# A change to a kernel

A Trainium2 kernel in raw Bass. Each change is traced through the code before it is run; then its result is given, and at the end why.

## The kernel

This version passes the check below. Parts that the changes do not touch are left out, as marked.

~~~python
from contextlib import ExitStack
import concourse.bass as bass
from concourse import mybir
ALU = mybir.AluOpType
ACT = mybir.ActivationFunctionType
AX_X = mybir.AxisListType.X
AX_XY = mybir.AxisListType.XY
F32 = mybir.dt.float32
F32R = mybir.dt.float32r
I32 = mybir.dt.int32
P = 128
B = 512
F = 39
D = 16
H = 128
TB = P // D
TILES = B // TB
QT = 4
QB = QT * TB
QN = QT * P
QUADS = TILES // QT
SHIFTS = (F + 1) // 2
SPC = 3
CHUNKS = -(-SHIFTS // SPC)
REP = SPC * F
XROWS = REP + CHUNKS - 1
FPG = P // QB
GATHERS = -(-F // FPG)
DG = 4
DI = D // DG
SIZES = [4, 4, 4, 4, 4, 4, 4, 4, 3, 4]
FIRST = [sum(SIZES[:g]) for g in range(len(SIZES))]
GROUPS = len(SIZES)
YBANKS = 5
KIND = "AADAADAADA"
DVE_GROUPS = [g for g in range(GROUPS) if KIND[g] == "D"]
ACT_GROUPS = [g for g in range(GROUPS) if KIND[g] == "A"]
DVE_STEPS = sum(SIZES[g] for g in DVE_GROUPS)
DVE_DONE = {g: sum(SIZES[x] for x in DVE_GROUPS if x <= g) for g in DVE_GROUPS}
ACT_STEPS = len(ACT_GROUPS)
SLOT = [4, 0, 6, 2, 8, 11, 13]
ADDED = [(0, 1), (2, 3)]
EARLY = slice(4, 10)
EARLY_FIRST = slice(0, 10)
LATE = [slice(10, 16), slice(11, 17)]
ACCS = [10, 16]
BIASED = 15
PAIRS = 17
REDUCTIONS = 2
MULTIPLIED_IN = {(0, 0): [2], (0, 1): [3], (1, 0): [4], (1, 1): [5], (2, 0): [6]}
MULTIPLIED_AHEAD = {(3, 1): [0, 1]}
GATHERED_IN = {(0, 1): range(0, 2), (1, 1): range(2, 4), (2, 1): range(4, 8), (3, 0): range(8, 9),
               (3, 1): range(9, GATHERS)}
REPEATED_IN = (1, 1)
TURNED_AFTER, KEPT_AFTER = (2, 4), (2, 6)
THIRD_TURNED_AFTER, THIRD_KEPT_AFTER = (2, 9), (3, 0)
SUMMED_AFTER = {(0, 2): 0, (0, 5): 1, (0, 8): 2, (1, 1): 3, (1, 8): 4, (2, 8): 5, (3, 2): 6}
SECOND_SUMMED_AFTER = {(1, 9): 0, (2, 1): 1, (2, 3): 2, (2, 5): 3, (2, 7): 4, (3, 0): 5, (3, 2): 6}
FIRST_SUMMED_AFTER = {2: [0], 3: [1], 4: [2], 5: [3], 6: [4], 7: [5, 6]}
SECOND_REGROUPED_AFTER, SECOND_TURNED_AFTER, SECOND_KEPT_AFTER = 3, 7, 7
SUM_D_AFTER = 6
MLP_AFTER = {(0, 3): (0, 0), (1, 3): (1, 0), (2, 3): (0, 1), (3, 3): (1, 1)}
TURNS = ([("w2", g) for g in range(GROUPS)] + [("w1", g) for g in range(4)] + [("w0", 0), ("w0", 1)]
         + [("w1", g) for g in range(4, GROUPS)] + [("dense", 0)])
SPLIT_TURNS = [n for n, (what, g) in enumerate(TURNS) if what == "w1"]
W0_PARTS = 3
W2_PARTS = GROUPS // 2
SYM = F + CHUNKS - 1
def wait(engine, semaphore, value):
    if value > 0:
        engine.wait_ge(semaphore, value)
def gather_rows(g):
    return QB * min(FPG, F - FPG * g)
def laid_through(q):
    return 16 * FPG * DG * (q - 1)
def chunk_rows(c):
    return F * sum(c + CHUNKS * a < SHIFTS for a in range(SPC))
def build(nc, dense_ctx, ids, bases, table, W_top1, b_top1, W_top2, b_top2, W_top3, W0, b0, W1, b1, W2, b2, out):
    K1 = W_top1.shape[0]
    M1 = W_top1.shape[1]
    M2 = W_top2.shape[1]
    C = dense_ctx.shape[1]
    MC1, MC2 = M1 // P, M2 // P
    w2t_dram = nc.dram_tensor("w2t_dram", (P, F * H), F32, kind="Internal").ap()
    with ExitStack() as ctx:
        def sb(name, shape, dt=F32):
            return ctx.enter_context(nc.sbuf_tensor(name, shape, dt))
        def sem(name):
            return ctx.enter_context(nc.semaphore(name))
        ps_y = ctx.enter_context(nc.psum_tensor("ps_y", [P, YBANKS, 512], F32))
        ps_x1 = ctx.enter_context(nc.psum_tensor("ps_x1", [P, 512], F32))
        ps_tr = ctx.enter_context(nc.psum_tensor("ps_tr", [P, 512], F32))
        ps_g = ctx.enter_context(nc.psum_tensor("ps_g", [P, 512], F32))
        ps_h1 = [ps_tr[:], ps_x1[:], ps_y[:, 0, :], ps_y[:, 1, :]]
        ps_r3 = ps_y[:, 2, :]
        ps_h2 = [ps_y[:, 3, :], ps_y[:, 4, :]]
        ps_out = ps_g[0:1, :]
        w1_hi = sb("w1_hi", [P, F * H], F32R)
        w1_lo = sb("w1_lo", [P, F * H], F32R)
        w0t = sb("w0t", [P, CHUNKS, H])
        g_all = sb("g_all", [P, F + 1, B])
        room = sb("room", [P, (CHUNKS + 3) * QN])
        bz = room[:, 0:CHUNKS * QN].rearrange("p (c n) -> p c n", n=QN)
        xa = room[:, CHUNKS * QN:(CHUNKS + 1) * QN]
        x0 = room[:, (CHUNKS + 1) * QN:(CHUNKS + 3) * QN].rearrange("p (a n) -> p a n", n=QN)
        w2t = room[:, 0:F * H]
        ids_all = sb("ids_all", [P, QUADS * GATHERS], I32)
        base = sb("base", [P, GATHERS], I32)
        index = sb("index", [P, 2, GATHERS], I32)
# ... lines 110 to 112 left out
        ident = sb("ident", [P, P])
        mask = sb("mask", [P, TB])
        x1_hi = sb("x1_hi", [P, 2, QN], F32R)
        x1_lo = sb("x1_lo", [P, 2, QN], F32R)
        xt = sb("xt", [P, 2, QT, F])
        bd = sb("bd", [P, 2, QT, F + 1, TB])
        prod = sb("prod", [P, PAIRS, H, 2])
        x2 = sb("x2", [P, 2, H])
        r1 = sb("r1", [P, B])
        dense_t = sb("dense_t", [C, B])
# ... lines 123 to 134 left out
        wt1 = emb_room[:].rearrange("p (c m) -> p c m", m=M1)
        flat_g = g_all[:].rearrange("p j b -> p (j b)")
        w1_in = flat_g[:, 0:F * H]
        w2_in = flat_g[:, F * H:2 * F * H]
        w2_out = flat_g[:, 2 * F * H:3 * F * H]
        w0_in = flat_g[:, 3 * F * H + B:3 * F * H + B + F * F]
        dense_at = 3 * F * H + B + F * F
        dense_in = flat_g[:, dense_at:dense_at + B // P * C].rearrange("p (c d) -> p c d", d=C)
# ... lines 143 to 150 left out
        w1_ld = [sem(f"w1_ld_{g}") for g in range(GROUPS)]
        w2_ld = [sem(f"w2_ld_{n}") for n in range(W2_PARTS)]
# ... lines 153 to 164 left out
        prep_tr, prep_act, prep_dve = sem("prep_tr"), sem("prep_act"), sem("prep_dve")
        w2_saved = sem("w2_saved")
        laid_out = sem("laid_out")
        emb_made = sem("emb_made")
        emb_turned, x0_made = sem("emb_turned"), sem("x0_made")
# ... lines 170 to 173 left out
        z_made, z_used = sem("z_made"), sem("z_used")
        x1_hi_made, x1_lo_made = sem("x1_hi_made"), sem("x1_lo_made")
        xt_turned, xt_made, bd_made = sem("xt_turned"), sem("xt_made"), sem("bd_made")
        y_made = sem("y_made")
        dve_step, act_step, pool_step = sem("dve_step"), sem("act_step"), sem("pool_step")
        reduced = sem("reduced")
        g_summed, g_kept = sem("g_summed"), sem("g_kept")
        late_w2, late_mlp = sem("late_w2"), sem("late_mlp")
        r1_made = sem("r1_made")
        r1_done, r3_summed, r3_made = sem("r1_done"), sem("r3_summed"), sem("r3_made")
        h1_summed, h1_made = sem("h1_summed"), sem("h1_made")
        h2_summed, h2_made = sem("h2_summed"), sem("h2_made")
        y_summed, y_out, stored = sem("y_summed"), sem("y_out"), sem("stored")
        block = ctx.enter_context(nc.Block())
        def share_rest(queue, a):
            at = -CHUNKS * a % F
            queue.dma_start(xa[F * a:F * (a + 1), P:], x0[at:at + F, 0, P:]).then_inc(first_shared, 16)
        def cut_rest(queue, c):
            n = chunk_rows(c)
            queue.dma_start(bz[0:n, c, P:], x0[c:c + n, 0, P:]).then_inc(first_window[c], 16)
        def regroup(copy, q, f):
            n = len(range(f, F, FPG))
            for e in range(DG):
                ins = copy(packed[QB * e:QB * (e + 1), f:F:FPG, :],
                           rows[QB * f:QB * (f + 1), q, 0:n, DI * e:DI * (e + 1)])
            return ins
        @block.sync
        def _(sp):
            def lay_out(q):
                wait(sp, gathered[q % 2], 16 * GATHERS * (q // 2 + 1))
                wait(sp, emb_turned, q)
                for f in range(FPG):
                    n = len(range(f, F, FPG))
                    src = rows[QB * f:QB * (f + 1), q % 2, 0:n, :]
                    for e in range(DG):
                        sp.dma_start(packed[QB * e:QB * (e + 1), f:F:FPG, :],
                                     src[:, :, DI * e:DI * (e + 1)]).then_inc(laid_out, 16)
            def share_rows(q, landed):
                wait(sp, z_made, CHUNKS * q)
                for a in range(SPC):
                    at = -CHUNKS * a % F
                    sp.dma_start(xa[F * a:F * (a + 1), :], x0[at:at + F, q % 2, :]).then_inc(landed, 16)
            def cut_window(q, c, landed):
                wait(sp, z_used, CHUNKS * (q - 1) + c + 1)
                n = chunk_rows(c)
                sp.dma_start(bz[0:n, c, :], x0[c:c + n, q % 2, :]).then_inc(landed, 16)
            sp.dma_start(ids_all[:], ids).then_inc(ids_ld, 16)
            sp.dma_start(dense_in, dense_ctx.rearrange("(c p) d -> p c d", p=P)).then_inc(dense_ld, 16)
            for dst, src in ((b0_col[:], b0), (b2_col[:], b2)):
                sp.dma_start(dst, src.rearrange("(c p) -> p c", p=P),
                             allow_slow_non_contiguous=True).then_inc(small_ld, 16)
            sp.dma_start(b1_row[:], b1.rearrange("(a h) -> a h", a=1).broadcast_to([P, H])).then_inc(small_ld, 16)
            for n in range(W2_PARTS):
                cols = slice(FIRST[2 * n] * H, (FIRST[2 * n + 1] + SIZES[2 * n + 1]) * H)
                sp.dma_start(w2_in[:, cols], W2[:, cols]).then_inc(w2_ld[n], 16)
            for g in range(GROUPS):
                cols = slice(FIRST[g] * H, (FIRST[g] + SIZES[g]) * H)
                sp.dma_start(w1_in[:, cols], W1[:, cols]).then_inc(w1_ld[g], 16)
            sp.wait_ge(x0_made, 1)
            for a in range(SPC):
                share_rest(sp, a)
            for c in range(1, CHUNKS, 2):
                cut_rest(sp, c)
            sp.wait_ge(prep_act, len(TURNS))
            sp.dma_start(w2t_dram, w2_out).then_inc(w2_saved, 16)
            for q in range(1, QUADS):
                sp.wait_ge(x0_made, q + 1)
                share_rows(q, shared[q % 2])
                for c in range(1, CHUNKS):
                    cut_window(q, c, cut[q % 2])
                if q + 1 < QUADS:
                    lay_out(q + 1)
                if q == 2:
                    for dst, src in ((bt1[:], b_top1), (bt2[:], b_top2)):
                        sp.dma_start(dst, src.rearrange("(c p) -> p c", p=P),
                                     allow_slow_non_contiguous=True).then_inc(late_mlp, 16)
                    sp.dma_start(wt3[:], W_top3.rearrange("(c p) a -> p (c a)", p=P),
                                 allow_slow_non_contiguous=True).then_inc(late_mlp, 16)
            sp.wait_ge(emb_turned, QUADS)
            sp.dma_start(wt1[:, 0:K1 // P, :],
                         W_top1[0:K1 // P * P, :].rearrange("(c p) m -> p c m", p=P)).then_inc(late_mlp, 16)
            sp.dma_start(wt1[0:C, K1 // P, :], W_top1[K1 // P * P:K1, :]).then_inc(late_mlp, 16)
            sp.dma_start(wt2[:], W_top2.rearrange("(c p) m -> p c m", p=P)).then_inc(late_mlp, 16)
            sp.wait_ge(w2_saved, 16)
            sp.wait_ge(z_used, CHUNKS * QUADS)
            sp.wait_ge(xt_turned, QUADS)
            sp.dma_start(w2t, w2t_dram).then_inc(late_w2, 16)
            sp.wait_ge(y_out, 1)
            sp.dma_start(out.rearrange("b a -> a b"), y_row[0:1, :]).then_inc(stored, 16)
            sp.wait_ge(stored, 16)
        @block.gpsimd
        def _(pool):
            def make_index(q):
                wait(pool, laid_out, laid_through(q - 2) if q > 3 else 0)
                if q == 2:
                    pool.wait_ge(regrouped_dve, 1)
# ... lines 270 to 276 left out
            def gather(q, g):
                n = gather_rows(g)
                pool.indirect_dma_start(
                    out=rows[0:n, q % 2, g, :], out_offset=None, in_=table,
                    in_offset=bass.IndirectOffsetOnAxis(ap=index[0:n, q % 2, g:g + 1], axis=0),
                ).then_inc(gathered[q % 2], 16)
            def repeat_rows(q):
                if q == 1:
                    pool.wait_ge(regrouped_pool, 1)
                    pool.wait_ge(regrouped_act, 2)
                else:
                    pool.wait_ge(laid_out, laid_through(q))
                n, last = F * DI, (XROWS - REP) * DI
                nc.gpsimd.tensor_copy(emb_room[:, n:SPC * n].rearrange("p (r n) -> p r n", n=n),
                                      emb_room[:, None, 0:n].broadcast_to([P, SPC - 1, n]))
                nc.gpsimd.tensor_copy(emb_room[:, SPC * n:SPC * n + last], emb_room[:, 0:last]).then_inc(emb_made, 1)
            def multiply(q, c):
                if c == 0:
                    wait(pool, shared[q % 2], 16 * SPC * ((q + 1) // 2))
                    wait(pool, z_used, CHUNKS * (q - 1) + 1)
                if c == 1:
                    wait(pool, cut[q % 2], 16 * (CHUNKS - 1) * ((q + 1) // 2))
                r = chunk_rows(c)
                window = bz[0:r, c, :] if c else x0[0:r, q % 2, :]
                nc.gpsimd.tensor_tensor(bz[0:r, c, :], window, xa[0:r, :], ALU.mult).then_inc(z_made, 1)
            def add_groups(T, n):
                a, b = ADDED[n]
                wait(pool, act_step, ACT_STEPS * T + b + 1)
                nc.gpsimd.tensor_tensor(prod[:, SLOT[a]:SLOT[a] + 2], prod[:, SLOT[a]:SLOT[a] + 2],
                                        prod[:, SLOT[b]:SLOT[b] + 2], ALU.add).then_inc(pool_step, 1)
# ... lines 307 to 353 left out
        def _(act):
            act.dma_start(base[:], bases).then_inc(ids_ld, 16)
            part = F * F // W0_PARTS
            for n in range(W0_PARTS):
                cols = slice(part * n, part * (n + 1))
                act.dma_start(w0_in[:, cols], W0[:, cols]).then_inc(w0_ld, 16)
            def keep_x0(q):
                wait(act, z_made, CHUNKS * (q - 1))
                wait(act, emb_turned, q + 1)
                dst = x0[0:XROWS, q % 2, :].rearrange("p (t d b) -> p d t b", d=D, b=TB)
                src = ps_tr[0:XROWS].rearrange("p (d t b) -> p d t b", d=D, b=TB)
                nc.scalar.copy(dst, src).then_inc(x0_made, 1)
            def keep_xt(q):
                wait(act, dve_step, DVE_STEPS * QT * (q - 1))
                wait(act, xt_turned, q + 1)
                src = ps_tr[:, 0:QT * (F + 1)].rearrange("p (t j) -> p t j", t=QT)[:, :, 0:F]
                nc.scalar.copy(xt[:, q % 2], src).then_inc(xt_made, 1)
            def keep_x1(q):
                wait(act, y_made, GROUPS * QT * (q - 1))
                wait(act, z_used, CHUNKS * (q + 1))
                nc.scalar.activation(x1_hi[:, q % 2, :], ps_x1[:], ACT.Identity,
                                     bias=b0_col[:, 0:1]).then_inc(x1_hi_made, 1)
            def keep_turn(n):
                act.wait_ge(prep_tr, n + 1)
                bank = ps_y[:, n % YBANKS, :]
                what, g = TURNS[n]
                if what in ("w1", "w2"):
                    cols = slice(FIRST[g] * H, (FIRST[g] + SIZES[g]) * H)
                    dst, src = (w1_hi if what == "w1" else w2_out)[:, cols], bank[:, 0:SIZES[g] * H]
                elif what == "w0":
                    c = 4 * g
                    full = [x for x in range(c, min(c + 4, CHUNKS)) if chunk_rows(x) == REP]
                    if c + 4 >= CHUNKS:
                        r = chunk_rows(CHUNKS - 1)
                        nc.scalar.copy(w0t[0:r, CHUNKS - 1, :], bank[0:r, len(full) * H:(len(full) + 1) * H])
                    dst = w0t[0:REP, c:c + len(full), :]
                    src = bank[0:REP, 0:len(full) * H].rearrange("p (c h) -> p c h", h=H)
                else:
                    dst, src = dense_t[:], bank[0:C, :]
                nc.scalar.copy(dst, src).then_inc(prep_act, 1)
            for n in range(len(TURNS)):
                keep_turn(n)
            act.wait_ge(gathered[0], 16 * GATHERS)
            for f in range(FPG // 2, FPG):
                ins = regroup(nc.scalar.copy, 0, f)
            ins.then_inc(regrouped_act, 1)
            act.wait_ge(emb_turned, 1)
            first = x0[0:XROWS, 0, 0:P].rearrange("p (d b) -> p d b", b=TB)
            rest = x0[0:XROWS, 0, P:].rearrange("p (t d b) -> p d t b", d=D, b=TB)
# ... lines 403 to 408 left out
            for c in range(2, CHUNKS, 2):
                cut_rest(act, c)
            act.wait_ge(small_ld, 16 * 3)
            act.wait_ge(first_summed, 1)
            nc.scalar.activation(x1_hi[:, 0, 0:P], ps_x1[:, 0:P], ACT.Identity,
                                 bias=b0_col[:, 0:1]).then_inc(first_x1_hi, 1)
# ... lines 415 to 417 left out
            def keep_rest_x1():
                act.wait_ge(z_used, CHUNKS)
                nc.scalar.activation(x1_hi[:, 0, P:], ps_x1[:, P:], ACT.Identity,
                                     bias=b0_col[:, 0:1]).then_inc(x1_hi_made, 1)
            def scale(T, g):
                k = ACT_GROUPS.index(g)
                q, ti = T // QT, T % QT
                wait(act, reduced, REDUCTIONS * (T - 1) + (1 if k < 5 else 2))
                wait(act, y_made, GROUPS * T + g + 1)
                for m in range(SIZES[g]):
                    ins = nc.scalar.activation(prod[:, SLOT[k] + m // 2, :, m % 2], ps_y[:, g % YBANKS, m * H:(m + 1) * H],
                                               ACT.Copy, scale=xt[:, q % 2, ti, FIRST[g] + m:FIRST[g] + m + 1])
                ins.then_inc(act_step, 1)
            def keep_g(T):
                if T == 0:
                    act.wait_ge(w2_saved, 16)
                wait(act, g_summed, T + 1)
                src = ps_g[:, 0:(F + 1) * TB].rearrange("p (j b) -> p j b", b=TB)
                nc.scalar.copy(g_all[:, :, T * TB:(T + 1) * TB], src).then_inc(g_kept, 1)
            for T in range(TILES):
                q, ti = T // QT, T % QT
                if ti == 0:
                    act.wait_ge(xt_made, q + 1)
                for g in ACT_GROUPS:
                    scale(T, g)
# ... lines 443 to 448 left out
                    if (T, g) == (0, SECOND_REGROUPED_AFTER):
                        act.wait_ge(gathered[1], 16 * GATHERS)
                        for f in range(FPG // 2):
                            ins = regroup(nc.scalar.copy, 1, f)
# ... lines 453 to 456 left out
                        keep_x0(q + 2)
                    if g == 7 and T > 0:
                        keep_g(T - 1)
            keep_g(TILES - 1)
            act.wait_ge(bsum_made, 1)
            act.wait_ge(r3_summed, 1)
            nc.scalar.activation(r3, ps_r3, ACT.Identity, bias=b02_sum[:, 1:2]).then_inc(r3_made, 1)
            for m in range(MC1):
                act.wait_ge(h1_summed, m + 1)
                nc.scalar.activation(h1[:, m, :], ps_h1[m], ACT.Relu, bias=bt1[:, m:m + 1]).then_inc(h1_made, 1)
            for m in range(MC2):
                act.wait_ge(h2_summed, m + 1)
                nc.scalar.activation(h2[:, m, :], ps_h2[m], ACT.Relu, bias=bt2[:, m:m + 1]).then_inc(h2_made, 1)
            act.wait_ge(y_summed, 1)
            nc.scalar.copy(y_row[0:1, :], ps_out).then_inc(y_out, 1)
        @block.vector
        def _(dve):
# ... lines 474 to 491 left out
            def pair_sums(c, a, j, n):
                u = (j - CHUNKS * a) % F
                chunks = sum(x + CHUNKS * a < SHIFTS for x in range(CHUNKS)) - c
                dst = w0_sym[:, 0:CHUNKS * REP].rearrange("p (c r) -> p c r", r=REP)[:, c:c + chunks, F * a + j:F * a + j + n]
                at = F * (j + c) + u
                return nc.vector.tensor_copy(dst, sym_rows(at, chunks, n))
            def sym_rows(at, chunks, n):
                src = sym[:, at:at + 1]
                return bass.AP(src.tensor, src.offset, [list(src.ap[0]), [F, chunks], [F + 1, n]])
# ... lines 501 to 506 left out
            def spread(q):
                wait(dve, g_summed, QT * (q - 1))
                wait(dve, xt_made, q + 1)
                src = ps_tr[:, 0:QT * (F + 1)].rearrange("p (t j) -> p t j", t=QT)[:, :, 0:F]
                nc.vector.tensor_tensor(bd[:, q % 2, :, 0:F, :],
                                        src[:, :, :, None].broadcast_to([P, QT, F, TB]),
                                        mask[:, None, None, :].broadcast_to([P, QT, F, TB]),
                                        ALU.mult).then_inc(bd_made, 1)
            def split_x1(q):
                dve.wait_ge(x1_hi_made, q + 1)
                nc.vector.scalar_tensor_tensor(out=x1_lo[:, q % 2, :], in0=ps_x1[:], scalar=b0_col[:, 0:1],
                                               in1=x1_hi[:, q % 2, :], op0=ALU.add,
                                               op1=ALU.subtract).then_inc(x1_lo_made, 1)
            def sum_x1(q):
                nc.vector.tensor_reduce(r1[:, QB * q:QB * (q + 1)].rearrange("p (t b) -> p t b", b=TB),
                                        ps_x1[:].rearrange("p (t d b) -> p t b d", d=D, b=TB), AX_X,
                                        ALU.add).then_inc(r1_made, 1)
            for n in SPLIT_TURNS:
                what, g = TURNS[n]
                dve.wait_ge(prep_act, n + 1)
                cols = slice(FIRST[g] * H, (FIRST[g] + SIZES[g]) * H)
                nc.vector.tensor_tensor(w1_lo[:, cols], ps_y[:, n % YBANKS, 0:SIZES[g] * H], w1_hi[:, cols],
                                        ALU.subtract).then_inc(prep_dve, 1)
            dve.wait_ge(gathered[0], 16 * GATHERS)
            for f in range(FPG // 2):
# ... lines 532 to 536 left out
            nc.vector.tensor_copy(emb_room[:, n:SPC * n].rearrange("p (r n) -> p r n", n=n),
                                  emb_room[:, None, 0:n].broadcast_to([P, SPC - 1, n]))
            nc.vector.tensor_copy(emb_room[:, SPC * n:SPC * n + last], emb_room[:, 0:last]).then_inc(emb_made, 1)
            dve.wait_ge(first_x0, 1)
            dve.wait_ge(first_xa, 1)
            nc.vector.tensor_tensor(bz[0:REP, 0, 0:P], x0[0:REP, 0, 0:P], xa[0:REP, 0:P], ALU.mult).then_inc(first_z, 1)
            for n in range(CHUNKS // 2):
                dve.wait_ge(first_moved, n + 1)
# ... lines 545 to 550 left out
            def multiply_rest(c):
                r = chunk_rows(c)
                if c > 0:
                    dve.wait_ge(first_window[c], 16)
                else:
                    dve.wait_ge(first_shared, 16 * SPC)
                nc.vector.tensor_tensor(bz[0:r, c, P:], bz[0:r, c, P:] if c else x0[0:r, 0, P:], xa[0:r, P:],
                                        ALU.mult).then_inc(z_made, 1)
            def split_rest_x1():
                dve.wait_ge(x1_hi_made, 1)
                nc.vector.scalar_tensor_tensor(out=x1_lo[:, 0, P:], in0=ps_x1[:, P:], scalar=b0_col[:, 0:1],
                                               in1=x1_hi[:, 0, P:], op0=ALU.add,
                                               op1=ALU.subtract).then_inc(x1_lo_made, 1)
            for c in range(3):
                multiply_rest(c)
            def scale_and_sum(T, g):
                q, ti = T // QT, T % QT
                dve.wait_ge(y_made, GROUPS * T + g + 1)
                for m in range(SIZES[g]):
                    done = DVE_DONE[g] - SIZES[g] + m
                    a = prod[:, ACCS[T % 2], :, done % 2]
                    y = ps_y[:, g % YBANKS, m * H:(m + 1) * H]
                    x = xt[:, q % 2, ti, FIRST[g] + m:FIRST[g] + m + 1]
                    wait(dve, dve_step, DVE_STEPS * T + done - 1)
                    if done < 2:
                        ins = nc.vector.tensor_scalar(a, y, x, None, ALU.mult)
                    else:
                        ins = nc.vector.scalar_tensor_tensor(out=a, in0=y, scalar=x, in1=a, op0=ALU.mult, op1=ALU.add)
                    ins.then_inc(dve_step, 1)
            def reduce_early(T):
                dve.wait_ge(act_step, ACT_STEPS * T + 5)
                wait(dve, pool_step, len(ADDED) * (T + 1 - QT))
                wait(dve, reduced, REDUCTIONS * T)
                nc.vector.tensor_reduce(prod[:, BIASED, :, 0], prod[:, EARLY if T >= QT else EARLY_FIRST].rearrange("p n h l -> p h n l"), AX_XY,
                                        ALU.add).then_inc(reduced, 1)
            def reduce_late(T):
                dve.wait_ge(act_step, ACT_STEPS * (T + 1))
                dve.wait_ge(dve_step, DVE_STEPS * (T + 1))
                dve.wait_ge(reduced, REDUCTIONS * T + 1)
                wait(dve, g_summed, T - 1)
                nc.vector.tensor_reduce(x2[:, T % 2, :], prod[:, LATE[T % 2]].rearrange("p n h l -> p h n l"), AX_XY,
                                        ALU.add).then_inc(reduced, 1)
# ... lines 593 to 595 left out
            for T in range(TILES):
# ... lines 597 to 617 left out
                scale_and_sum(T, DVE_GROUPS[2])
                if ti == 1 and q + 1 < QUADS:
                    spread(q + 1)
                if T == TILES - QT:
                    dve.wait_ge(bsum_made, 1)
                    dve.wait_ge(r1_made, QUADS)
                    nc.vector.tensor_scalar(r1[:], r1[:], b02_sum[:, 0:1], None, ALU.add).then_inc(r1_done, 1)
            reduce_late(TILES - 1)
        @block.tensor
        def _(pe):
            def turn_rows(q):
                pe.wait_ge(emb_made, q + 1)
                wait(pe, bd_made, q)
                for d in range(DI):
                    ins = nc.tensor.transpose(ps_tr[0:XROWS, d * P:(d + 1) * P], packed[:, :, d], ident[:])
                ins.then_inc(emb_turned, 1)
            def turn_x(q):
                pe.wait_ge(x0_made, q + 1)
                for t in range(QT):
                    ins = nc.tensor.transpose(ps_tr[:, t * (F + 1):t * (F + 1) + F],
                                              x0[0:F, q % 2, t * P:(t + 1) * P], ident[0:F, 0:F])
                ins.then_inc(xt_turned, 1)
            def layer0(q, c):
                r = chunk_rows(c)
                if c == 0:
                    wait(pe, x1_lo_made, q)
                    wait(pe, r1_made, q)
                pe.wait_ge(z_made, CHUNKS * q + c + 1)
                nc.tensor.matmul(ps_x1[:], w0t[0:r, c, :], bz[0:r, c, :], start=c == 0,
                                 stop=c == CHUNKS - 1).then_inc(z_used, 1)
            def turn_prep(n):
                if n >= YBANKS:
                    pe.wait_ge(prep_act, n - YBANKS + 1)
                    if n - YBANKS in SPLIT_TURNS:
                        pe.wait_ge(prep_dve, SPLIT_TURNS.index(n - YBANKS) + 1)
                bank = ps_y[:, n % YBANKS, :]
                what, g = TURNS[n]
                if what in ("w1", "w2"):
                    pe.wait_ge(w1_ld[g] if what == "w1" else w2_ld[g // 2], 16)
                if what in ("w1", "w2"):
                    src = w1_in if what == "w1" else w2_in
                    for m in range(SIZES[g]):
                        j = FIRST[g] + m
                        ins = nc.tensor.transpose(bank[:, m * H:(m + 1) * H], src[:, j * H:(j + 1) * H], ident[:])
                elif what == "w0":
                    pe.wait_ge(w0_summed, 1)
                    for c in range(4 * g, min(4 * g + 4, CHUNKS)):
                        r = chunk_rows(c)
                        ins = nc.tensor.transpose(bank[0:r, (c - 4 * g) * H:(c - 4 * g + 1) * H],
                                                  w0_sym[:, c * REP:c * REP + r], ident[:])
                else:
                    pe.wait_ge(dense_ld, 16)
                    for c in range(B // P):
                        ins = nc.tensor.transpose(bank[0:C, c * P:(c + 1) * P], dense_in[:, c, :], ident[:])
                ins.then_inc(prep_tr, 1)
            pe.wait_ge(ident_made, 1)
            for n in range(len(TURNS)):
                turn_prep(n)
            turn_rows(0)
            pe.wait_ge(prep_act, len(TURNS))
            pe.wait_ge(prep_dve, len(SPLIT_TURNS))
            pe.wait_ge(pick_made, 1)
            pe.wait_ge(first_x0, 1)
            first = x0[0:XROWS, 0, 0:P]
            nc.tensor.matmul(ps_g[0:REP, 0:P], pick[0:XROWS, :], first, start=True, stop=True).then_inc(first_xa_moved, 1)
            for c in range(1, CHUNKS):
                ins = nc.tensor.matmul(ps_y[0:REP, (c - 1) // 2, (c - 1) % 2 * P:((c - 1) % 2 + 1) * P],
# ... lines 685 to 697 left out
            def sum_rest(c):
                pe.wait_ge(z_made, c + 1)
                r = chunk_rows(c)
                nc.tensor.matmul(ps_x1[:, P:], w0t[0:r, c, :], bz[0:r, c, P:], start=c == 0,
                                 stop=c == CHUNKS - 1).then_inc(z_used, 1)
            def layer1(T, g):
                h, ti = T // QT % 2, T % QT
                n = slice(ti * P, (ti + 1) * P)
                before, t = (g - YBANKS, T) if g >= YBANKS else (g + YBANKS, T - 1)
                if KIND[before] == "D":
                    wait(pe, dve_step, DVE_STEPS * t + DVE_DONE[before])
                else:
                    wait(pe, act_step, ACT_STEPS * t + ACT_GROUPS.index(before) + 1)
                cols = slice(FIRST[g] * H, (FIRST[g] + SIZES[g]) * H)
                y = ps_y[:, g % YBANKS, 0:SIZES[g] * H]
                hi, lo = x1_hi[:, h, n], x1_lo[:, h, n]
                nc.tensor.matmul(y, hi, w1_hi[:, cols], start=True, stop=False)
                nc.tensor.matmul(y, hi, w1_lo[:, cols], start=False, stop=False)
                nc.tensor.matmul(y, lo, w1_hi[:, cols], start=False, stop=True).then_inc(y_made, 1)
            def known_mlp1(m, part):
                if (m, part) == (0, 0):
                    pe.wait_ge(late_mlp, 16 * 6)
                    pe.wait_ge(bd_made, QUADS)
                    pe.wait_ge(x1_lo_made, QUADS)
                    pe.wait_ge(r1_made, QUADS)
                if (m, part) == (0, 1):
                    pe.wait_ge(r1_done, 1)
                w, z = (wt1[0:C, 3, m * P:(m + 1) * P], dense_t[:]) if part == 0 else (wt1[:, 0, m * P:(m + 1) * P], r1[:])
                nc.tensor.matmul(ps_h1[m], w, z, start=part == 0, stop=False)
            def sum_d(T):
                pe.wait_ge(reduced, REDUCTIONS * (T + 1))
                pe.wait_ge(bd_made, T // QT + 1)
                wait(pe, g_kept, T)
                nc.tensor.matmul(ps_g[:, 0:(F + 1) * TB], x2[:, T % 2, :],
                                 bd[:, T // QT % 2, T % QT].rearrange("p j b -> p (j b)"),
                                 start=True, stop=True).then_inc(g_summed, 1)
            for T in range(TILES):
                q, ti = T // QT, T % QT
# ... lines 736 to 738 left out
                elif T == 1 or ti == 0:
                    pe.wait_ge(x1_lo_made, q + 1)
                for g in range(GROUPS):
                    layer1(T, g)
                    if nxt and (ti, g) == (1, 4):
                        turn_x(q + 1)
                    if g == SUM_D_AFTER and T > 0:
                        sum_d(T - 1)
                    if T == 0:
                        for c in FIRST_SUMMED_AFTER.get(g, ()):
# ... lines 749 to 753 left out
                    order = SUMMED_AFTER if q > 0 else SECOND_SUMMED_AFTER
                    if nxt and (ti, g) in order:
                        layer0(q + 1, order[ti, g])
                    if not nxt and (ti, g) in MLP_AFTER:
                        known_mlp1(*MLP_AFTER[ti, g])
            for m in range(2, MC1):
                if m == 2:
                    pe.wait_ge(dve_step, DVE_STEPS * (TILES - 1) + DVE_DONE[YBANKS])
                else:
                    pe.wait_ge(act_step, ACT_STEPS * (TILES - 1) + ACT_GROUPS.index(YBANKS + 1) + 1)
                for part in range(2):
                    known_mlp1(m, part)
            sum_d(TILES - 1)
            pe.wait_ge(late_w2, 16)
            pe.wait_ge(g_kept, TILES)
            pe.wait_ge(act_step, ACT_STEPS * TILES)
            for j in range(F):
                ins = nc.tensor.matmul(ps_r3, w2t[:, j * H:(j + 1) * H], g_all[:, j, :], start=j == 0, stop=j == F - 1)
            ins.then_inc(r3_summed, 1)
            for m in range(MC1):
                nc.tensor.matmul(ps_h1[m], wt1[:, 1, m * P:(m + 1) * P], g_all[:, F, :], start=False, stop=False)
            pe.wait_ge(r3_made, 1)
            for m in range(MC1):
                nc.tensor.matmul(ps_h1[m], wt1[:, 2, m * P:(m + 1) * P], r3, start=False,
                                 stop=True).then_inc(h1_summed, 1)
            for half in (range(MC1 - 1), range(MC1 - 1, MC1)):
                for m in range(MC2):
# ... lines 781 to 791 left out
_TABLES = [f"tbl_{f}" for f in range(F)]
_REST = ["W_top1", "b_top1", "W_top2", "b_top2", "W_top3", "L0_rec_W0", "L0_rec_b0", "L0_rec_W1", "L0_rec_b1",
         "L0_rec_W2", "L0_rec_b2"]
def kernel(**inputs):
# ... lines 796 to 811 left out
    for name, a in laid_out.items():
        a = _np.ascontiguousarray(a)
        arrays[f"in_{name}"] = a
        aps[name] = nc.dram_tensor(f"in_{name}", a.shape, _mybir.dt.from_np(a.dtype), kind="ExternalInput").ap()
    out = nc.dram_tensor("out_y", (B, 1), F32, kind="ExternalOutput").ap()
# ... lines 817 to 820 left out
~~~

## The check

Each version is built for the chip and then run in the instruction-level simulator with its race detector on. The run must end, and the outputs must be finite and agree with the reference within bounds. A version can fail by a data race, a semaphore race, a deadlock, NaN or inf, wrong values, a read of memory that it has not written, or a refusal by the build. The simulator fills memory that was never written with NaN and refuses most reads of bytes that still belong to an earlier tile.

## Change 1, to the kernel above

~~~diff
--- before.py
+++ after.py
@@ -59,12 +59,19 @@
 FIRST_SUMMED_AFTER = {2: [0], 3: [1], 4: [2], 5: [3], 6: [4], 7: [5, 6]}
 SECOND_REGROUPED_AFTER, SECOND_TURNED_AFTER, SECOND_KEPT_AFTER = 3, 7, 7
 SUM_D_AFTER = 6
-MLP_AFTER = {(0, 3): (0, 0), (1, 3): (1, 0), (2, 3): (0, 1), (3, 3): (1, 1)}
-TURNS = ([("w2", g) for g in range(GROUPS)] + [("w1", g) for g in range(4)] + [("w0", 0), ("w0", 1)]
-         + [("w1", g) for g in range(4, GROUPS)] + [("dense", 0)])
+TURNS = ([("w1", g) for g in range(4)] + [("w0", 0), ("w0", 1)] + [("w1", g) for g in range(4, GROUPS)]
+         + [("dense", 0)])
+PREP_BANKS = YBANKS + 2
 SPLIT_TURNS = [n for n, (what, g) in enumerate(TURNS) if what == "w1"]
 W0_PARTS = 3
-W2_PARTS = GROUPS // 2
+W2_SIZE = 4
+W2_GROUPS = -(-F // W2_SIZE)
+W2_PARTS = W2_GROUPS // 2
+W2_TURNED_IN = {QT * (n // 2 + 1 + n % 2) + (0 if n % 2 else 3): n for n in range(W2_GROUPS)}
+W2_TURNED_AFTER = 4
+W2_SAVED_BEHIND = 4
+HALF = B // 2
+RING = 4
 SYM = F + CHUNKS - 1
 def wait(engine, semaphore, value):
     if value > 0:
@@ -81,7 +88,8 @@
     M2 = W_top2.shape[1]
     C = dense_ctx.shape[1]
     MC1, MC2 = M1 // P, M2 // P
-    w2t_dram = nc.dram_tensor("w2t_dram", (P, F * H), F32, kind="Internal").ap()
+    w2_dram = [nc.dram_tensor(f"w2_{what}_dram", (P, W2_GROUPS * W2_SIZE * H), F32, kind="Internal").ap()
+               for what in ("hi", "lo")]
     with ExitStack() as ctx:
         def sb(name, shape, dt=F32):
             return ctx.enter_context(nc.sbuf_tensor(name, shape, dt))
@@ -95,6 +103,8 @@
         ps_r3 = ps_y[:, 2, :]
         ps_h2 = [ps_y[:, 3, :], ps_y[:, 4, :]]
         ps_out = ps_g[0:1, :]
+        def prep_bank(n):
+            return (ps_y[:, n % PREP_BANKS, :] if n % PREP_BANKS < YBANKS else (ps_x1, ps_g)[n % PREP_BANKS - YBANKS])
         w1_hi = sb("w1_hi", [P, F * H], F32R)
         w1_lo = sb("w1_lo", [P, F * H], F32R)
         w0t = sb("w0t", [P, CHUNKS, H])
@@ -103,7 +113,7 @@
         bz = room[:, 0:CHUNKS * QN].rearrange("p (c n) -> p c n", n=QN)
         xa = room[:, CHUNKS * QN:(CHUNKS + 1) * QN]
         x0 = room[:, (CHUNKS + 1) * QN:(CHUNKS + 3) * QN].rearrange("p (a n) -> p a n", n=QN)
-        w2t = room[:, 0:F * H]
+        w2_hi, w2_lo = w1_hi, w1_lo
         ids_all = sb("ids_all", [P, QUADS * GATHERS], I32)
         base = sb("base", [P, GATHERS], I32)
         index = sb("index", [P, 2, GATHERS], I32)
@@ -114,6 +124,8 @@
         mask = sb("mask", [P, TB])
         x1_hi = sb("x1_hi", [P, 2, QN], F32R)
         x1_lo = sb("x1_lo", [P, 2, QN], F32R)
+        g_hi = sb("g_hi", [P, RING, B], F32R)
+        g_lo = [x[:, par, :] for par in range(2) for x in (x1_hi, x1_lo)]
         xt = sb("xt", [P, 2, QT, F])
         bd = sb("bd", [P, 2, QT, F + 1, TB])
         prod = sb("prod", [P, PAIRS, H, 2])
@@ -135,8 +147,10 @@
         wt1 = emb_room[:].rearrange("p (c m) -> p c m", m=M1)
         flat_g = g_all[:].rearrange("p j b -> p (j b)")
         w1_in = flat_g[:, 0:F * H]
-        w2_in = flat_g[:, F * H:2 * F * H]
-        w2_out = flat_g[:, 2 * F * H:3 * F * H]
+        w2_rows = W2_SIZE * H // HALF
+        def w2_home(low, g, n=1):
+            at = (0 if low else W2_GROUPS * w2_rows) + w2_rows * g
+            return g_all[:, at:at + w2_rows * n, HALF:]
         w0_in = flat_g[:, 3 * F * H + B:3 * F * H + B + F * F]
         dense_at = 3 * F * H + B + F * F
         dense_in = flat_g[:, dense_at:dense_at + B // P * C].rearrange("p (c d) -> p c d", d=C)
@@ -178,9 +192,12 @@
         dve_step, act_step, pool_step = sem("dve_step"), sem("act_step"), sem("pool_step")
         reduced = sem("reduced")
         g_summed, g_kept = sem("g_summed"), sem("g_kept")
-        late_w2, late_mlp = sem("late_w2"), sem("late_mlp")
+        w2_turned, w2_hi_made, w2_lo_made = sem("w2_turned"), sem("w2_hi_made"), sem("w2_lo_made")
+        late_mlp = sem("late_mlp")
+        late_w2 = [sem(f"late_w2_{n}") for n in range(GROUPS // 2)]
+        g_hi_made, g_lo_made, g_used = sem("g_hi_made"), sem("g_lo_made"), sem("g_used")
         r1_made = sem("r1_made")
-        r1_done, r3_summed, r3_made = sem("r1_done"), sem("r3_summed"), sem("r3_made")
+        r1_done, r3_made = sem("r1_done"), sem("r3_made")
         h1_summed, h1_made = sem("h1_summed"), sem("h1_made")
         h2_summed, h2_made = sem("h2_summed"), sem("h2_made")
         y_summed, y_out, stored = sem("y_summed"), sem("y_out"), sem("stored")
@@ -223,9 +240,6 @@
                 sp.dma_start(dst, src.rearrange("(c p) -> p c", p=P),
                              allow_slow_non_contiguous=True).then_inc(small_ld, 16)
             sp.dma_start(b1_row[:], b1.rearrange("(a h) -> a h", a=1).broadcast_to([P, H])).then_inc(small_ld, 16)
-            for n in range(W2_PARTS):
-                cols = slice(FIRST[2 * n] * H, (FIRST[2 * n + 1] + SIZES[2 * n + 1]) * H)
-                sp.dma_start(w2_in[:, cols], W2[:, cols]).then_inc(w2_ld[n], 16)
             for g in range(GROUPS):
                 cols = slice(FIRST[g] * H, (FIRST[g] + SIZES[g]) * H)
                 sp.dma_start(w1_in[:, cols], W1[:, cols]).then_inc(w1_ld[g], 16)
@@ -234,8 +248,22 @@
                 share_rest(sp, a)
             for c in range(1, CHUNKS, 2):
                 cut_rest(sp, c)
-            sp.wait_ge(prep_act, len(TURNS))
-            sp.dma_start(w2t_dram, w2_out).then_inc(w2_saved, 16)
+            def load_w2(n):
+                cols = 2 * W2_SIZE * H
+                have = min(F * H - cols * n, cols)
+                full = have // HALF
+                dst = w2_home(True, 2 * n, 2)
+                sp.dma_start(dst[:, 0:full, :],
+                             W2[:, cols * n:cols * n + full * HALF].rearrange("p (r c) -> p r c", c=HALF)).then_inc(w2_ld[n], 16)
+                if have > full * HALF:
+                    sp.dma_start(dst[:, full, 0:have - full * HALF],
+                                 W2[:, cols * n + full * HALF:cols * n + have]).then_inc(w2_ld[n], 16)
+            def save_w2(n):
+                sp.wait_ge(w2_lo_made, 2 * n + 2)
+                cols = slice(2 * W2_SIZE * H * n, 2 * W2_SIZE * H * (n + 1))
+                for low in range(2):
+                    sp.dma_start(w2_dram[low][:, cols].rearrange("p (r c) -> p r c", c=HALF),
+                                 w2_home(low, 2 * n, 2)).then_inc(w2_saved, 16)
             for q in range(1, QUADS):
                 sp.wait_ge(x0_made, q + 1)
                 share_rows(q, shared[q % 2])
@@ -243,6 +271,12 @@
                     cut_window(q, c, cut[q % 2])
                 if q + 1 < QUADS:
                     lay_out(q + 1)
+                if q <= W2_PARTS:
+                    if q == 1:
+                        sp.wait_ge(prep_tr, len(TURNS))
+                    load_w2(q - 1)
+                if 0 <= q - W2_SAVED_BEHIND < W2_PARTS:
+                    save_w2(q - W2_SAVED_BEHIND)
                 if q == 2:
                     for dst, src in ((bt1[:], b_top1), (bt2[:], b_top2)):
                         sp.dma_start(dst, src.rearrange("(c p) -> p c", p=P),
@@ -254,10 +288,12 @@
                          W_top1[0:K1 // P * P, :].rearrange("(c p) m -> p c m", p=P)).then_inc(late_mlp, 16)
             sp.dma_start(wt1[0:C, K1 // P, :], W_top1[K1 // P * P:K1, :]).then_inc(late_mlp, 16)
             sp.dma_start(wt2[:], W_top2.rearrange("(c p) m -> p c m", p=P)).then_inc(late_mlp, 16)
-            sp.wait_ge(w2_saved, 16)
-            sp.wait_ge(z_used, CHUNKS * QUADS)
-            sp.wait_ge(xt_turned, QUADS)
-            sp.dma_start(w2t, w2t_dram).then_inc(late_w2, 16)
+            sp.wait_ge(w2_saved, 32 * W2_PARTS)
+            for n in range(GROUPS // 2):
+                sp.wait_ge(y_made, GROUPS * (TILES - 1) + 2 * n + 2)
+                cols = slice(FIRST[2 * n] * H, (FIRST[2 * n + 1] + SIZES[2 * n + 1]) * H)
+                for low, dst in enumerate((w2_hi, w2_lo)):
+                    sp.dma_start(dst[:, cols].bitcast(F32), w2_dram[low][:, cols]).then_inc(late_w2[n], 16)
             sp.wait_ge(y_out, 1)
             sp.dma_start(out.rearrange("b a -> a b"), y_row[0:1, :]).then_inc(stored, 16)
             sp.wait_ge(stored, 16)
@@ -375,11 +411,11 @@
                                      bias=b0_col[:, 0:1]).then_inc(x1_hi_made, 1)
             def keep_turn(n):
                 act.wait_ge(prep_tr, n + 1)
-                bank = ps_y[:, n % YBANKS, :]
+                bank = prep_bank(n)
                 what, g = TURNS[n]
-                if what in ("w1", "w2"):
+                if what == "w1":
                     cols = slice(FIRST[g] * H, (FIRST[g] + SIZES[g]) * H)
-                    dst, src = (w1_hi if what == "w1" else w2_out)[:, cols], bank[:, 0:SIZES[g] * H]
+                    dst, src = w1_hi[:, cols], bank[:, 0:SIZES[g] * H]
                 elif what == "w0":
                     c = 4 * g
                     full = [x for x in range(c, min(c + 4, CHUNKS)) if chunk_rows(x) == REP]
@@ -429,8 +465,8 @@
                                                ACT.Copy, scale=xt[:, q % 2, ti, FIRST[g] + m:FIRST[g] + m + 1])
                 ins.then_inc(act_step, 1)
             def keep_g(T):
-                if T == 0:
-                    act.wait_ge(w2_saved, 16)
+                if T == TILES // 2:
+                    act.wait_ge(w2_saved, 32 * W2_PARTS)
                 wait(act, g_summed, T + 1)
                 src = ps_g[:, 0:(F + 1) * TB].rearrange("p (j b) -> p j b", b=TB)
                 nc.scalar.copy(g_all[:, :, T * TB:(T + 1) * TB], src).then_inc(g_kept, 1)
@@ -457,9 +493,18 @@
                         keep_x0(q + 2)
                     if g == 7 and T > 0:
                         keep_g(T - 1)
+                    if g == 6 and T in W2_TURNED_IN:
+                        n = W2_TURNED_IN[T]
+                        act.wait_ge(w2_turned, n + 1)
+                        nc.scalar.copy(w2_home(False, n).bitcast(F32R),
+                                       ps_tr[:].rearrange("p (r c) -> p r c", c=HALF)).then_inc(w2_hi_made, 1)
             keep_g(TILES - 1)
+            act.wait_ge(g_kept, TILES)
+            for j in range(F):
+                wait(act, g_used, j - RING + 1)
+                nc.scalar.copy(g_hi[:, j % RING, :], g_all[:, j, :]).then_inc(g_hi_made, 1)
             act.wait_ge(bsum_made, 1)
-            act.wait_ge(r3_summed, 1)
+            act.wait_ge(g_used, F)
             nc.scalar.activation(r3, ps_r3, ACT.Identity, bias=b02_sum[:, 1:2]).then_inc(r3_made, 1)
             for m in range(MC1):
                 act.wait_ge(h1_summed, m + 1)
@@ -525,7 +570,7 @@
                 what, g = TURNS[n]
                 dve.wait_ge(prep_act, n + 1)
                 cols = slice(FIRST[g] * H, (FIRST[g] + SIZES[g]) * H)
-                nc.vector.tensor_tensor(w1_lo[:, cols], ps_y[:, n % YBANKS, 0:SIZES[g] * H], w1_hi[:, cols],
+                nc.vector.tensor_tensor(w1_lo[:, cols], prep_bank(n)[:, 0:SIZES[g] * H], w1_hi[:, cols],
                                         ALU.subtract).then_inc(prep_dve, 1)
             dve.wait_ge(gathered[0], 16 * GATHERS)
             for f in range(FPG // 2):
@@ -618,11 +663,23 @@
                 scale_and_sum(T, DVE_GROUPS[2])
                 if ti == 1 and q + 1 < QUADS:
                     spread(q + 1)
+                if T in W2_TURNED_IN:
+                    n = W2_TURNED_IN[T]
+                    dve.wait_ge(w2_hi_made, n + 1)
+                    nc.vector.tensor_tensor(w2_home(True, n).bitcast(F32R),
+                                            ps_tr[:].rearrange("p (r c) -> p r c", c=HALF),
+                                            w2_home(False, n), ALU.subtract).then_inc(w2_lo_made, 1)
                 if T == TILES - QT:
                     dve.wait_ge(bsum_made, 1)
                     dve.wait_ge(r1_made, QUADS)
                     nc.vector.tensor_scalar(r1[:], r1[:], b02_sum[:, 0:1], None, ALU.add).then_inc(r1_done, 1)
             reduce_late(TILES - 1)
+            for j in range(F):
+                if j < RING:
+                    dve.wait_ge(y_made, GROUPS * (TILES - (QT if j < 2 else 0)))
+                dve.wait_ge(g_hi_made, j + 1)
+                nc.vector.tensor_tensor(g_lo[j % RING], g_all[:, j, :], g_hi[:, j % RING, :].bitcast(F32),
+                                        ALU.subtract).then_inc(g_lo_made, 1)
         @block.tensor
         def _(pe):
             def turn_rows(q):
@@ -633,10 +690,22 @@
                 ins.then_inc(emb_turned, 1)
             def turn_x(q):
                 pe.wait_ge(x0_made, q + 1)
+                wait(pe, w2_lo_made, sum(T <= QT * (q - 1) for T in W2_TURNED_IN))
                 for t in range(QT):
                     ins = nc.tensor.transpose(ps_tr[:, t * (F + 1):t * (F + 1) + F],
                                               x0[0:F, q % 2, t * P:(t + 1) * P], ident[0:F, 0:F])
                 ins.then_inc(xt_turned, 1)
+            def turn_w2(T):
+                n = W2_TURNED_IN[T]
+                if n % 2 == 0:
+                    pe.wait_ge(w2_ld[n // 2], 16 if n // 2 < W2_PARTS - 1 else 32)
+                pe.wait_ge(x0_made, T // QT + 3 if n % 2 == 0 else T // QT + 2)
+                wait(pe, w2_lo_made, n)
+                src = w2_home(True, n)
+                for m in range(min(W2_SIZE, F - W2_SIZE * n)):
+                    ins = nc.tensor.transpose(ps_tr[:, m * H:(m + 1) * H],
+                                              src[:, m // 2, m % 2 * H:(m % 2 + 1) * H], ident[:])
+                ins.then_inc(w2_turned, 1)
             def layer0(q, c):
                 r = chunk_rows(c)
                 if c == 0:
@@ -646,19 +715,17 @@
                 nc.tensor.matmul(ps_x1[:], w0t[0:r, c, :], bz[0:r, c, :], start=c == 0,
                                  stop=c == CHUNKS - 1).then_inc(z_used, 1)
             def turn_prep(n):
-                if n >= YBANKS:
-                    pe.wait_ge(prep_act, n - YBANKS + 1)
-                    if n - YBANKS in SPLIT_TURNS:
-                        pe.wait_ge(prep_dve, SPLIT_TURNS.index(n - YBANKS) + 1)
-                bank = ps_y[:, n % YBANKS, :]
+                if n >= PREP_BANKS:
+                    pe.wait_ge(prep_act, n - PREP_BANKS + 1)
+                    if n - PREP_BANKS in SPLIT_TURNS:
+                        pe.wait_ge(prep_dve, SPLIT_TURNS.index(n - PREP_BANKS) + 1)
+                bank = prep_bank(n)
                 what, g = TURNS[n]
-                if what in ("w1", "w2"):
-                    pe.wait_ge(w1_ld[g] if what == "w1" else w2_ld[g // 2], 16)
-                if what in ("w1", "w2"):
-                    src = w1_in if what == "w1" else w2_in
+                if what == "w1":
+                    pe.wait_ge(w1_ld[g], 16)
                     for m in range(SIZES[g]):
                         j = FIRST[g] + m
-                        ins = nc.tensor.transpose(bank[:, m * H:(m + 1) * H], src[:, j * H:(j + 1) * H], ident[:])
+                        ins = nc.tensor.transpose(bank[:, m * H:(m + 1) * H], w1_in[:, j * H:(j + 1) * H], ident[:])
                 elif what == "w0":
                     pe.wait_ge(w0_summed, 1)
                     for c in range(4 * g, min(4 * g + 4, CHUNKS)):
@@ -714,16 +781,14 @@
                 nc.tensor.matmul(y, hi, w1_hi[:, cols], start=True, stop=False)
                 nc.tensor.matmul(y, hi, w1_lo[:, cols], start=False, stop=False)
                 nc.tensor.matmul(y, lo, w1_hi[:, cols], start=False, stop=True).then_inc(y_made, 1)
-            def known_mlp1(m, part):
-                if (m, part) == (0, 0):
+            def known_mlp1(m, parts):
+                if (m, parts[0]) == (0, 3):
                     pe.wait_ge(late_mlp, 16 * 6)
-                    pe.wait_ge(bd_made, QUADS)
-                    pe.wait_ge(x1_lo_made, QUADS)
-                    pe.wait_ge(r1_made, QUADS)
-                if (m, part) == (0, 1):
                     pe.wait_ge(r1_done, 1)
-                w, z = (wt1[0:C, 3, m * P:(m + 1) * P], dense_t[:]) if part == 0 else (wt1[:, 0, m * P:(m + 1) * P], r1[:])
-                nc.tensor.matmul(ps_h1[m], w, z, start=part == 0, stop=False)
+                known = {3: dense_t[:], 0: r1[:], 1: g_all[:, F, :]}
+                for part in parts:
+                    k = C if part == 3 else P
+                    nc.tensor.matmul(ps_h1[m], wt1[0:k, part, m * P:(m + 1) * P], known[part], start=part == 3, stop=False)
             def sum_d(T):
                 pe.wait_ge(reduced, REDUCTIONS * (T + 1))
                 pe.wait_ge(bd_made, T // QT + 1)
@@ -742,6 +807,8 @@
                     layer1(T, g)
                     if nxt and (ti, g) == (1, 4):
                         turn_x(q + 1)
+                    if T in W2_TURNED_IN and g == W2_TURNED_AFTER:
+                        turn_w2(T)
                     if g == SUM_D_AFTER and T > 0:
                         sum_d(T - 1)
                     if T == 0:
@@ -754,24 +821,24 @@
                     order = SUMMED_AFTER if q > 0 else SECOND_SUMMED_AFTER
                     if nxt and (ti, g) in order:
                         layer0(q + 1, order[ti, g])
-                    if not nxt and (ti, g) in MLP_AFTER:
-                        known_mlp1(*MLP_AFTER[ti, g])
+            pe.wait_ge(dve_step, DVE_STEPS * (TILES - 1) + DVE_DONE[YBANKS])
+            pe.wait_ge(act_step, ACT_STEPS * (TILES - 1) + ACT_GROUPS.index(YBANKS + 1) + 1)
+            for m in range(2):
+                known_mlp1(m, (3, 0))
+            sum_d(TILES - 1)
             for m in range(2, MC1):
-                if m == 2:
-                    pe.wait_ge(dve_step, DVE_STEPS * (TILES - 1) + DVE_DONE[YBANKS])
-                else:
-                    pe.wait_ge(act_step, ACT_STEPS * (TILES - 1) + ACT_GROUPS.index(YBANKS + 1) + 1)
-                for part in range(2):
-                    known_mlp1(m, part)
-            sum_d(TILES - 1)
-            pe.wait_ge(late_w2, 16)
+                known_mlp1(m, (3, 0))
             pe.wait_ge(g_kept, TILES)
-            pe.wait_ge(act_step, ACT_STEPS * TILES)
             for j in range(F):
-                ins = nc.tensor.matmul(ps_r3, w2t[:, j * H:(j + 1) * H], g_all[:, j, :], start=j == 0, stop=j == F - 1)
-            ins.then_inc(r3_summed, 1)
+                part = next(n for n in range(GROUPS // 2) if j < FIRST[2 * n + 1] + SIZES[2 * n + 1])
+                pe.wait_ge(late_w2[part], 32)
+                pe.wait_ge(g_lo_made, j + 1)
+                w_hi, w_lo = w2_hi[:, j * H:(j + 1) * H], w2_lo[:, j * H:(j + 1) * H]
+                nc.tensor.matmul(ps_r3, w_hi, g_hi[:, j % RING, :], start=j == 0, stop=False)
+                nc.tensor.matmul(ps_r3, w_lo, g_hi[:, j % RING, :], start=False, stop=False)
+                nc.tensor.matmul(ps_r3, w_hi, g_lo[j % RING], start=False, stop=j == F - 1).then_inc(g_used, 1)
             for m in range(MC1):
-                nc.tensor.matmul(ps_h1[m], wt1[:, 1, m * P:(m + 1) * P], g_all[:, F, :], start=False, stop=False)
+                known_mlp1(m, (1,))
             pe.wait_ge(r3_made, 1)
             for m in range(MC1):
                 nc.tensor.matmul(ps_h1[m], wt1[:, 2, m * P:(m + 1) * P], r3, start=False,
~~~

### Trace

1. Hunks, in order.
 - Constants: `TURNS` loses its w2 entries (13 left). `PREP_BANKS` is 7. `W2_TURNED_IN` gives {7:0, 8:1, 11:2, 12:3, 15:4, 16:5, 19:6, 20:7, 23:8, 24:9}, with W2_GROUPS 10, W2_PARTS 5, HALF 256 and RING 4.
 - DRAM: two [128, 5120] scratch tensors replace one.
 - `prep_bank` adds `ps_x1` and `ps_g`. `w2_hi, w2_lo` alias `w1_hi, w1_lo`. `g_hi` is new (8192 bytes per partition), and `g_lo` is four slices of `x1_hi`/`x1_lo`. `w2_home` lies in the upper columns of `g_all`.
 - Semaphores: w2_turned, w2_hi_made, w2_lo_made, late_w2 as a list, g_hi_made, g_lo_made, g_used. `r3_summed` goes.
 - SP: `load_w2`, `save_w2`, and late loads in five parts.
 - ACT: preparation banks, `keep_g` wait, w2 high copy, g_hi ring, r3 wait.
 - DVE: w2 low part, g_lo ring.
 - PE: wait in `turn_x`, `turn_w2`, seven-bank `turn_prep`, moved `known_mlp1`, three products per j for ps_r3.

2. Preparation banks. n=5 and n=12 use `ps_x1`; n=6 uses `ps_g`. Turn 7 reuses bank 0 after prep_act 1 and prep_dve 1; turn 12 reuses ps_x1 after prep_act 6, and turn 5 is w0, which has no DVE reader. SPLIT_TURNS is [0..3, 6..11], so turn 6 is its fifth entry and is read by DVE through `prep_bank`. The next uses of ps_g and ps_x1 follow `pe.wait_ge(prep_act, len(TURNS))` and `pe.wait_ge(prep_dve, len(SPLIT_TURNS))`. Only `turn_rows(0)` precedes those waits, and it writes ps_tr. This closes.

3. Where do the W2 homes lie? `w2_rows` is 512 // 256 = 2. Low rows are 2g, 0..19; high rows are 20+2g, 20..39. `g_all` has 40 rows, so the last slice ends at 40. Columns are 256..511. `keep_g(T)` for T=0..31 writes columns 0..255, disjoint.

4. Does a load overwrite preparation data still in use? `load_w2(0)` waits `prep_tr` 13, after every w1, w0_sym and dense transpose. Raw `w0_in` is summed before PE passes `w0_summed`. Some flat_g views are left out. The first `keep_g(0)` loses its w2_saved wait, but g_summed 1 is raised by PE after all 13 preparation turns. The Trainium skill states that matmuls complete in program order, so that semaphore covers them.

5. Load sizes. Parts 0..3 move 1024 columns as 4 rows of 256. Part 4 has 4992-4096 = 896: three rows, then 128 columns in a second DMA. Its semaphore reaches 32, and `turn_w2` asks 32 for part 4 and 16 otherwise. Odd n relies on the even turn before it on PE.

6. Does n=9 read unwritten bytes? It transposes min(4, 39-36)=3 blocks, whose raw columns were loaded. The ACT copy reads all of ps_tr, including columns 384..511. Turn n=8 wrote those on all 128 partitions. The values are finite, and the DRAM block for j=39 is never loaded back since the late columns end at 4992. No unwritten read.

7. The ps_tr sequence. In quad q: odd turn at (0,4), `turn_x(q+1)` at (1,4), rows by the constant at (2,4), even turn at (3,4); the exact calls for rows are partly left out.
 - T=7 waits x0_made 1+3=4, which `keep_x0(3)` gives.
 - T=8 waits w2_lo_made 1, thus DVE has finished n=0 and, through w2_hi_made, ACT has too.
 - T=9 runs `turn_x(3)`, waiting the count of turn tiles <= 8, which is 2.
 - T=24 is n=9; `turn_x(7)` at T=25 waits 10.
 `turn_rows(q+2)` waits bd_made, after `spread` and `keep_xt`. ACT and DVE reads of the bank are serial by `w2_hi_made`. No bank conflict.

8. Can these waits cycle? PE turns after layer1(T,4); ACT copies after its group 6; DVE subtracts after its group 8, whose y comes from PE without needing w2_lo_made of that tile. SP part 0 is issued in q=1, part 1 in q=2. Part 2, needed at T=15, needs z_used 21, reached in quad 1. Part 4, needed at T=23, needs z_used 35, reached in quad 3. Save 4 is in SP q=8: w2_lo_made 10 comes at T=24 and z_used 56 during quad 6. `keep_g(32)` is called at T=33 and wants 160 = 5*32, all issued by then. No cycle appears.

9. Are save and reload ordered? `save_w2(n)` waits w2_lo_made 2n+2, which also orders the high copies. ACT cannot overwrite upper g_all columns before w2_saved 160. SP waits the same total before reading DRAM. The Trainium skill warns that DMAs in flight on one semaphore can fill each other's count; here the full total covers all the saves. Columns agree: block j lies at 128j.

10. Late load over w1. Part n waits y_made 630+2n+2; those groups' last hi/lo reads are then complete. Each late_w2[n] gets 32. PE's part boundaries are j < 8, 16, 24, 32, 39, matching. The destination is bitcast to F32, so the SP queue performs no cast, which the skill allows only on GpSimd. The source bits were already rounded by F32R writes on ACT and DVE. Matmul operands are still read as F32R.

11. The g rings. j=0,1 use parity 0 of x1 and wait y_made 600, past T=59, its last reader. j=2,3 wait 640. For j=4, ACT waits g_used 1; DVE waits g_hi_made 5, so g_lo[0] is free as well. j=38 waits g_used 35, covering j=34. PE j waits g_lo_made j+1, which follows g_hi. `act.wait_ge(g_kept, TILES)` covers the ACT read after its own writes.

12. Removed waits. ps_r3 is bank 2, last read by ACT group 7; the dropped act_step 448 wait is implied by g_kept 64, since `keep_g(63)` needs sum_d(63), which needs reduced 128, and `reduce_late(63)` waits act_step 448. For known_mlp1 into ps_tr, `sum_d(60)` already waited bd_made 16. For ps_x1, PE waited x1_lo_made 16 at T=60, and r1_done follows r1_made 16. ps_y banks 0 and 1 are guarded by group 5's dve_step and group 6's act_step.

13. Accumulation. ps_h1[m] starts with part 3 only, then 0, 1, then r3 with stop. ps_r3 starts on the first of 117 products. Banks are separate. `g_all[:, F, :]` follows g_kept 64. r3 waits g_used 39, the final product.

14. Space. The growth is 8192 bytes. Printed tensors including g_hi come to roughly 197,600 bytes against about 212,992 usable; emb_room, rows and the MLP tensors are left out, so the total cannot be formed. It remains the main residual risk.

15. Forecast: no fault is found. The riskiest new access is the reuse of ps_tr for W2 between turns, closed by `wait(pe, w2_lo_made, sum(T <= QT * (q - 1) for T in W2_TURNED_IN))` together with `wait(pe, w2_lo_made, n)` and the x0_made wait. A pass is expected, with a refusal over space or an operand as the remaining doubt.

Verdict before the run: it passes the check (chance of passing: 82 in 100).

### Result

The version passed the check. It also gave the right result on a Trainium2 chip.

## Why change 1 passed

A near version failed with a data race:

~~~text
RaceCondition: Single-core race (core 0)
READ(g_all) without proper synchronization with prior op WRITE(g_all) which is Activation instruction #1956, but this READ is only synchronized with Activation instructions through #1955.
Prior Instruction I-4657 : ACT TensorCopy wait:S[g_summed]>=64 out=[dt.float32@g_all_set+504:[[20480, 128], [512, 40], [1, 8]]] in=[dt.float32@ps_g_set:[[512, 128], [1, 320]]]  update:S[g_kept]++1
Current Instruction I-4658 : ACT TensorCopy out=[dt.float32r@g_hi_set:[[2048, 128], [1, 512]]] in=[dt.float32@g_all_set:[[20480, 128], [1, 512]]]  update:S[g_hi_made]++1
~~~

From that version to this one:

~~~diff
--- before.py
+++ after.py
@@ -500,4 +500,5 @@
                                        ps_tr[:].rearrange("p (r c) -> p r c", c=HALF)).then_inc(w2_hi_made, 1)
             keep_g(TILES - 1)
+            act.wait_ge(g_kept, TILES)
             for j in range(F):
                 wait(act, g_used, j - RING + 1)
~~~

The riskiest place is the new ring at the end of the ACT block. `keep_g(TILES - 1)` writes columns 504 to 511 of all 40 rows of `g_all`. The same engine then reads row 0, all 512 columns, in `nc.scalar.copy(g_hi[:, j % RING, :], g_all[:, j, :])`.

Nothing else orders the first read: at j=0, `wait(act, g_used, j - RING + 1)` has a value of -3 and emits no wait. `act.wait_ge(g_kept, TILES)` holds the copy until the 64th write has incremented `g_kept`.

The near version differs only by lacking that line. Its message names this pair: I-4657 writes `g_all_set+504` with `S[g_kept]++1`, and I-4658 reads `g_all_set` with no wait.

The rule comes from the message: a same-engine read after write must be synchronized through the writing instruction; following it in the ACT stream is not enough. The Bass rules say same-engine waits are often required. The Trainium skill's page on the Vector engine measures stale same-engine reads without a semaphore; for plain ACT copies it gives no such measurement. The near version's effect on a chip is not run.

The trace in hindsight. The forecast was right. Step 11 decided it: "`act.wait_ge(g_kept, TILES)` covers the ACT read after its own writes", the very line the near version lacks. Step 15 ranked the `ps_tr` reuse as riskiest; the near run shows only the `g_all` read failing. Step 7 rested partly on left-out calls of the row transposes, step 4 on left-out `g_all` views, and step 14 on sizes not printed; the result settles the space and operand doubts for this build.

To carry over. When an engine gains an instruction reading what its own preceding instruction wrote, look for a wait on the writer's completion increment, and check that a helper such as `wait` really emits one on the first trip.
